# A change to a kernel

A Trainium2 kernel in raw Bass. Each change is traced through the code before it is run; then its result is given, and at the end why.

## The inputs

From the reference program:

~~~python
kernel_name = 'mk_gps_d1_gnn_r8_e12f5e'
~~~

The reference program's inputs, by name, type and shape:

~~~text
x: float32 [1250, 512]
src: int32 [41250]
dst: int32 [41250]
L0_gnn_W_self: float32 [512, 512]
L0_gnn_W_neigh: float32 [512, 512]
L0_gnn_b: float32 [512]
L0_mix_W_qkv: float32 [1536, 512]
L0_mix_b_qkv: float32 [1536]
L0_mix_W_out: float32 [512, 512]
L0_mix_b_out: float32 [512]
L0_ffn_router_w1: float32 [128, 512]
L0_ffn_router_b1: float32 [128]
L0_ffn_router_w2: float32 [8, 128]
L0_ffn_router_b2: float32 [8]
L0_ffn_norm_s_w: float32 [512]
L0_ffn_norm_s_b: float32 [512]
L0_ffn_norm_t_w: float32 [512]
L0_ffn_norm_t_b: float32 [512]
L0_ffn_sp_in_w: float32 [4, 1536, 512]
L0_ffn_sp_in_b: float32 [4, 1536]
L0_ffn_sp_out_w: float32 [4, 512, 512]
L0_ffn_sp_out_b: float32 [4, 512]
L0_ffn_tq_w: float32 [4, 512, 512]
L0_ffn_tq_b: float32 [4, 512]
L0_ffn_tk_w: float32 [4, 512, 512]
L0_ffn_tk_b: float32 [4, 512]
L0_ffn_tv_w: float32 [4, 512, 512]
L0_ffn_tv_b: float32 [4, 512]
L0_ffn_tp_w: float32 [4, 512, 512]
L0_ffn_tp_b: float32 [4, 512]
L0_ffn_cross_in_w: float32 [1536, 512]
L0_ffn_cross_in_b: float32 [1536]
L0_ffn_cross_out_w: float32 [512, 512]
L0_ffn_cross_out_b: float32 [512]
L0_ffn_norm_mlp_w: float32 [512]
L0_ffn_norm_mlp_b: float32 [512]
L0_ffn_mlp_w1: float32 [2048, 512]
L0_ffn_mlp_b1: float32 [2048]
L0_ffn_mlp_w2: float32 [512, 2048]
L0_ffn_mlp_b2: float32 [512]
~~~

## The kernel

This version passes the check below. Parts that the changes do not touch are left out, as marked.

~~~python
import numpy as np
from contextlib import ExitStack
import concourse.bass as bass
from concourse import mybir
F32 = mybir.dt.float32
F32R = mybir.dt.float32r
F16 = mybir.dt.float16
BF16 = mybir.dt.bfloat16
I32 = mybir.dt.int32
ACT = mybir.ActivationFunctionType
ALU = mybir.AluOpType
AX = mybir.AxisListType
NODES, D, HEADS, EXPERTS = 1250, 512, 8, 4
HD = D // HEADS
SCALE = HD ** -0.5
TOK = 125
NT = NODES // TOK
FB = D // 128
NP = 418
TP = 3 * NP
# ... lines 21 to 23 left out
NCH = EDGES // (ET * CH)
EPC = ET * CH
WIN = 32
NW = 40
# ... lines 28 to 31 left out
EPS = 1e-5
MLPQ = 4
BLK = FB * 128
V_GNN, V_MIX, V_MIXO = 0, 4, 16
V_SW, V_SB, V_TW, V_TB = 20, 24, 28, 32
V_CIN, V_COUT, V_MW, V_MB, V_M1, V_M2, V_R1 = 36, 48, 52, 56, 60, 76, 80
NVEC = 81
def slots_of(lengths):
    out = []
# ... lines 41 to 47 stand in the diff
        if SLOTS[k - d] == SLOTS[k]:
            return d
    return None
def since_in_loop(base, length, passes, r):
# ... lines 52 to 58 stand in the diff
AGG_OF, AGG_BANK = [0, 2, 3, 4], [0, 0, 3, 0]
RING = 4
OUT_BANK = 4
T_BANK, T_BANKS = 5, 3
AHEAD = 3
def score_plan(causal):
    plan, at = [], 1
    for n in range(2 * NT):
# ... lines 67 to 80 left out
        at = (at + count) % RING
# ... lines 82 to 84 left out
    for bank, first, n in pieces:
# ... lines 86 to 90 left out
def build(nc, A, out):
    ctx = ExitStack()
    with ctx:
        def sem(name):
            return ctx.enter_context(nc.semaphore(name))
        place = {"end": -(-nc.sbuf_base // 64) * 64}
        def sb(name, shape, dt, pos=None):
            pos = place["end"] if pos is None else pos
            size = 2 if dt in (F16, BF16) else 4
            for s in shape[1:]:
                size *= s
            place["end"] = pos + -(-size // 64) * 64
            assert place["end"] <= nc.sbuf_usable_end, name
            return nc.alloc_sbuf_tensor_at(name, shape, dt, offset=pos)
        ident = sb("ident", [128, 128], F32)
        identb = sb("identb", [128, 128], BF16)
        causal_mask = sb("causal_mask", [TOK, 3 * TOK], BF16)
        vecs = sb("vecs", [128, NVEC], F32)
# ... lines 109 to 112 left out
        w_raw = sb("w_raw", [128, 3, BLK], F32)
        w_hi = sb("w_hi", [128, 3, BLK], F32R)
        w_lo = sb("w_lo", [128, 3, BLK], F32R)
        xa_at = place["end"]
        xa_hi = sb("xa_hi", [128, FB, TP], F32R)
        xa_lo = sb("xa_lo", [128, FB, TP], F32R)
        xb_at = place["end"]
        xb_hi = sb("xb_hi", [128, FB, TP], F32R)
        xb_lo = sb("xb_lo", [128, FB, TP], F32R)
        feat_at = place["end"]
        feat = sb("feat", [128, FB, TP], F32)
        work_at = place["end"]
        tok_a = sb("tok_a", [TOK, NT, D], F32, work_at)
# ... lines 126 to 163 left out
        tok_b = sb("tok_b", [TOK, NT, D], F32, tok_b_at)
# ... lines 165 to 171 left out
        mean_col = sb("mean_col", [TOK, 1], F32)
        pooled = sb("pooled", [128, FB], F32)
        route = sb("route", [1, 64], F32)
# ... lines 175 to 181 stand in the diff
        q_stack = sb("q_stack", [128, 2, TP], F32R, work_at)
        k_hi = sb("k_hi", [128, 2, TP], F32R)
        k_lo = sb("k_lo", [128, 2, TP], F32R)
        v_feat = sb("v_feat", [128, TP], F32)
        v_tok = sb("v_tok", [TOK, NT, 2, 128], F32R)
        probs = sb("probs", [TOK, PROBS, NODES], F32)
        pt_hi = sb("pt_hi", [TOK, PT, 4 * TOK], F32R)
# ... lines 189 to 194 stand in the diff
        d_xt = nc.dram_tensor("d_xt", [2, 128, FB, TP], F32, kind="Internal").ap()
        s_const = sem("s_const")
        s_constv = sem("s_constv")
# ... lines 198 to 201 left out
        s_w_raw = [sem(f"s_w_raw{i}") for i in range(3)]
        s_w_split = sem("s_w_split")
        s_w_hi = sem("s_w_hi")
        s_w_used = sem("s_w_used")
        s_tr = sem("s_tr")
# ... lines 207 to 211 left out
        s_tmp = sem("s_tmp")
# ... lines 213 to 236 left out
        s_mixout = sem("s_mixout")
        s_x1 = sem("s_x1")
        s_st = sem("s_st")
# ... lines 240 to 246 stand in the diff
        s_route = sem("s_route")
        s_route_act = sem("s_route_act")
        s_ld_ev = sem("s_ld_ev")
# ... lines 250 to 268 left out
        s_o_half = sem("s_o_half")
        s_o = sem("s_o")
        s_xc_hi = sem("s_xc_hi")
# ... lines 272 to 295 stand in the diff
        NBATCH = [2 * sum(g + 1 if c else 5 for g in range(5)) for _, _, c in ATT]
        DELAY = [1, 0, 1]
        DELAY_DVE = [0, 0, 0]
# ... lines 299 to 351 left out
        def _(sp):
# ... lines 353 to 357 left out
            def weights(k, slot, ago, source):
                if ago is not None:
                    sp.wait_ge(s_w_split, k - ago + 1)
                sp.dma_start(w_raw[:, slot, :], source).then_inc(s_w_raw[slot], 16)
            def block_of(name, index):
                return A[name][bass.ds(index, 1), :, :].rearrange("o p n -> (o p) n")
# ... lines 364 to 386 left out
            for a, (name, base, _) in enumerate(ATT):
# ... lines 388 to 399 left out
                if a == 0:
                    sp.wait_ge(s_tr_act, 24)
                    sp.wait_ge(s_tmp, 24)
                    sp.dma_start(d_xt[0], f32(xb_hi[:, :, :])).then_inc(s_xt_st, 16)
                    sp.dma_start(d_xt[1], f32(xb_lo[:, :, :])).then_inc(s_xt_st, 16)
# ... lines 405 to 408 left out
                for j in range(4):
                    k = base + 12 + j
                    weights(k, SLOTS[k], since(k), block_of("w_" + name, first + 12 + j))
                if a == 0:
                    sp.wait_ge(s_w_used, base + 12)
# ... lines 414 to 432 stand in the diff
            pool.memset(ident[:, :], 0.0).then_inc(s_const, 1)
            pool.wait_ge(s_const, 1)
            pool.affine_select(out=ident[:, :], in_=ident[:, :], compare_op=ALU.not_equal, fill=1.0, base=0,
# ... lines 436 to 444 left out
            def carry_wait(column=20):
                return pool.tensor_tensor(pool_tick[:, column:column + 1], pool_tick[:, 21:22], pool_tick[:, 22:23], ALU.add)
            pool.memset(pool_tick[:, :], 0.0).then_inc(s_const, 1)
            pool.wait_ge(s_const, 9)
            def split(k, slot, ago, count):
                pool.wait_ge(s_w_raw[slot], 16 * count)
                if ago is not None:
                    pool.wait_ge(s_w_used, k - ago + 1)
                carry_wait()
# ... lines 454 to 459 stand in the diff
            def split_at(k):
                split(k, SLOTS[k], since(k), nth(k))
            def split_loop(base, length, i, r):
                per_pass = sum(x % 3 == r % 3 for x in range(length))
                split(base + length * i + r, r % 3, since_in_loop(base, length, 4, r), nth(base + r) + per_pass * i)
# ... lines 465 to 471 left out
            pool.wait_ge(s_x1, NT)
            pool.memset(mean_col[:, :], 1.0 / NODES).then_inc(s_const, 1)
            pool.iota(expert_no_i[:, :], [[0, 2], [1, EXPERTS]], base=-100, channel_multiplier=0).then_inc(s_const, 1)
            for a, (_, base, causal) in enumerate(ATT):
# ... lines 476 to 478 left out
                def prob(n, i):
                    pool.wait_ge(s_recip, 20 * (4 * a + i) + n + 1)
                    carry_wait(n)
                    p = probs[:, n % PROBS, 0:plan[n][0]]
                    pool.tensor_scalar(p, p, stats[:, n % PROBS, 7:8], 1.0, ALU.mult, ALU.mult).then_inc(s_prob, 1)
                with pool.Fori(0, 3) as i:
                    for n in range(10):
                        prob(n, i)
                    for r in range(3):
                        split_loop(base, 3, i + 1, r)
                    for n in range(10, 20):
                        prob(n, i)
# ... lines 491 to 503 stand in the diff
            flat = lambda ap: ap.rearrange("p (a n) -> p a n", a=3)
            act.wait_ge(s_constv, 2)
            def ln_root(n):
                act.wait_ge(s_ln, 8 * n + 3)
                act.activation(ln_r[:, 1, :], ln_r[:, 0, :], ACT.Sqrt).then_inc(s_ln_sqrt, 1)
            def banks_to_feature(base, targets):
                m = base
                for t0, nt in TB:
                    for f in range(FB):
                        act.wait_ge(s_tr, m + 1)
                        for x, (dst, sc, bi) in enumerate(targets):
                            o = dst[:, f, t0 * TOK:(t0 + nt) * TOK]
                            src = ps[:, 6 + m % 2, 0:nt * TOK]
                            if sc is None:
                                ins = act.activation(o, src, ACT.Copy)
                            else:
                                ins = act.activation(o, src, ACT.Identity, scale=vecs[:, sc + f:sc + f + 1],
                                                     bias=vecs[:, bi + f:bi + f + 1])
                        ins.then_inc(s_tr_act, 1)
                        m += 1
            ln_root(0)
            banks_to_feature(0, [(xa_hi, None, None)])
            act.activation(small[:, 6:7], small[:, 5:6], ACT.Copy).then_inc(s_win_free, 2)
# ... lines 527 to 542 left out
            with act.Fori(0, 4) as i:
                def mix_in(dst, bank, r, s):
                    act.wait_ge(s_w_used, W_MIX + 3 * i + (r + 1))
                    act.activation(flat(dst[:, :]), wide(bank), ACT.Identity,
                                   bias=vecs[:, bass.ds(V_MIX + 4 * r + i, 1)]).then_inc(s, 1)
# ... lines 548 to 568 left out
            for a, (name, base, causal) in enumerate(ATT):
# ... lines 570 to 574 left out
                with act.Fori(0, 4) as i:
                    P = 4 * a + i
                    act.wait_ge(s_w_used, base + 3 * i + 1)
                    for h in range(2):
                        lo = 64 * h
                        act.activation(flat(k_hi[lo:lo + 64, h, :]), ps[lo:lo + 64, 0:3, 0:NP], ACT.Identity,
                                       bias=bias[lo:lo + 64, bass.ds(b0 + i, 1)]).then_inc(s_k_hi, 1)
                    act.wait_ge(s_w_used, base + 3 * i + 2)
                    for h in range(2):
                        lo = 64 * h
                        act.activation(flat(q_stack[lo:lo + 64, h, :]), ps[lo:lo + 64, 3:6, 0:NP], ACT.Identity,
                                       bias=bias[lo:lo + 64, bass.ds(b0 + 4 + i, 1)]).then_inc(s_q_hi, 1)
# ... lines 587 to 594 left out
                    def half_out(g):
# ... lines 596 to 600 left out
                        act.activation(o_half[64 * h:64 * h + 64, :], ps[64 * (1 - h):64 * (1 - h) + 64, OUT_BANK, 0:2 * TOK],
                                       ACT.Copy).then_inc(s_o_half, 1)
                    act.wait_ge(s_w_used, base + 3 * i + 3)
                    v_bias = bias[:, bass.ds(b0 + 8 + i, 1)]
                    act.activation(v_feat[:, 2 * NP:TP], ps[:, 0, 0:NP], ACT.Identity, bias=v_bias)
                    act.activation(v_feat[:, 0:2 * NP].rearrange("p (a n) -> p a n", a=2), ps[:, 6:8, 0:NP],
                                   ACT.Identity, bias=v_bias).then_inc(s_v, 1)
# ... lines 608 to 618 left out
                    for what, m, g, b in order_behind(a, DELAY[a]):
                        if what == "s":
                            exps(m)
                        if what == "t":
                            act.wait_ge(s_pt, BASE_B[a] + nb * i + (m + 1))
                            if m >= PT:
                                act.wait_ge(s_pv, BASE_B[a] + nb * i + (m - PT + 1))
                            act.activation(pt_hi[:, m % PT, :], ps[0:TOK, T_BANK + m % T_BANKS, 0:4 * TOK], ACT.Copy)\
# ... lines 627 to 634 stand in the diff
                        act.wait_ge(s_xt_st, 32)
                        act.wait_ge(s_w_used, base + 12 + j + 1)
                        act.activation(flat(xb_hi[:, j, :]), wide(3 * (j % 2)), ACT.Identity,
                                       bias=sp_vecs[:, 12 + j:13 + j]).then_inc(s_pj_a, 1)
# ... lines 639 to 663 stand in the diff
            flat = lambda ap: ap.rearrange("p (a n) -> p a n", a=3)
            dve.memset(f32(xa_hi[:, :, NODES:TP]), 0.0)
            dve.memset(f32(xa_lo[:, :, NODES:TP]), 0.0)
            dve.memset(small[:, :], 0.0).then_inc(s_constv, 1)
            dve.wait_ge(s_const, 2)
            dve.tensor_copy(identb[:, :], ident[:, :]).then_inc(s_constv, 1)
            def norm(n, src, dst):
                for t in range(NT):
                    ins = dve.bn_stats(ln_stats[:, t, :], src[:, t, :])
                ins.then_inc(s_ln, 1)
                dve.wait_ge(s_ln, 8 * n + 1)
                for t in range(NT):
                    ins = dve.bn_aggr(ln_mv[:, t, :], ln_stats[:, t, :])
                ins.then_inc(s_ln, 1)
                dve.wait_ge(s_ln, 8 * n + 2)
                v, r, q, h = (ln_r[:, x, :] for x in range(4))
                dve.tensor_scalar(v, ln_mv[:, :, 1], EPS, None, ALU.add).then_inc(s_ln, 1)
                dve.wait_ge(s_ln_sqrt, n + 1)
                dve.reciprocal(q, r).then_inc(s_ln, 1)
                dve.wait_ge(s_ln, 8 * n + 4)
                dve.tensor_tensor(h, q, q, ALU.mult).then_inc(s_ln, 1)
                dve.wait_ge(s_ln, 8 * n + 5)
                dve.tensor_tensor(h, h, v, ALU.mult).then_inc(s_ln, 1)
                dve.wait_ge(s_ln, 8 * n + 6)
                dve.tensor_scalar(h, h, -0.5, 1.5, ALU.mult, ALU.add).then_inc(s_ln, 1)
                dve.wait_ge(s_ln, 8 * n + 7)
                dve.tensor_tensor(r, q, h, ALU.mult).then_inc(s_ln, 1)
                dve.wait_ge(s_ln, 8 * n + 8)
                for t in range(NT):
                    dve.tensor_scalar(dst[:, t, :], src[:, t, :], ln_mv[:, t, 0:1], ln_r[:, 1, t:t + 1],
                                      ALU.subtract, ALU.mult).then_inc(s_ln_done, 1)
            def banks_to_feature(base, targets):
                m = base
                for t0, nt in TB:
                    for f in range(FB):
                        dve.wait_ge(s_tr_act, m - GAP[base] + 1)
                        span = slice(t0 * TOK, (t0 + nt) * TOK)
                        src = ps[:, 6 + m % 2, 0:nt * TOK]
                        if targets[0][2] is None:
# ... lines 703 to 709 stand in the diff
                                ins = dve.tensor_scalar(norm_tmp[:, x, 0:nt * TOK], src, vecs[:, sc + f:sc + f + 1],
                                                        vecs[:, bi + f:bi + f + 1], ALU.mult, ALU.add)
                            ins.then_inc(s_tr_dve, 1)
                            dve.wait_ge(s_tr_dve, m - GAP[base] + 1)
                            for x, (hi, lo, sc, bi) in enumerate(targets):
                                ins = dve.tensor_tensor(lo[:, f, span], norm_tmp[:, x, 0:nt * TOK], f32(hi[:, f, span]),
                                                        ALU.subtract)
                                ins.then_inc(s_tmp, 1)
                        m += 1
# ... lines 719 to 865 left out
            for a, (name, base, causal) in enumerate(ATT):
# ... lines 867 to 871 left out
                with dve.Fori(0, 4) as i:
# ... lines 873 to 924 left out
                    for what, m, g, b in order_behind(a, DELAY_DVE[a]):
# ... lines 926 to 928 left out
                        if what == "t":
# ... lines 930 to 936 left out
                            dve.tensor_tensor(pt_lo[:, m % PT, :], ps[0:TOK, T_BANK + m % T_BANKS, 0:4 * TOK],
                                              f32(pt_hi[:, m % PT, :]), ALU.subtract).then_inc(s_pt_lo, 1)
                        if what == "o":
# ... lines 940 to 945 stand in the diff
                        .then_inc(s_xc_lo, 1)
                for j in range(FB):
                    bank = wide(3 * (j % 2))
                    if name == "sp":
                        dve.wait_ge(s_pj_a, j + 1)
                        dve.scalar_tensor_tensor(flat(xb_lo[:, j, :]), bank, sp_vecs[:, 12 + j:13 + j],
                                                 flat(f32(xb_hi[:, j, :])), ALU.add, ALU.subtract).then_inc(s_pj_d, 1)
                    if name == "tp":
                        dve.wait_ge(s_w_used, base + 12 + j + 1)
                        if j:
                            dve.wait_ge(s_pj_d, 4 + 3 * j)
                        dve.scalar_tensor_tensor(flat(proj_tmp[:, :]), bank, tp_vecs[:, 12 + j:13 + j],
                                                 flat(f32(xa_hi[:, j, :])), ALU.add, ALU.add).then_inc(s_pj_d, 1)
                        dve.wait_ge(s_pj_d, 4 + 3 * j + 1)
                        dve.tensor_tensor(proj_tmp[:, :], proj_tmp[:, :], f32(xa_lo[:, j, :]), ALU.add).then_inc(s_pj_d, 1)
# ... lines 961 to 992 stand in the diff
                pe.wait_ge(s_w_split, k + 1)
                parts = ((w_hi, x_hi), (w_hi, x_lo), (w_lo, x_hi))
                for c in range(FB):
                    for n, (w, x) in enumerate(parts):
                        for p in range(3):
                            ins = pe.matmul(ps[:, (bank + p) % 8, 0:NP], w[:, slot, 128 * c:128 * c + 128],
                                            x[:, c, NP * p:NP * p + NP], start=(first and c == 0 and n == 0),
                                            stop=(last and c == FB - 1 and n == 2))
                ins.then_inc(s_w_used, 1)
            def to_feature(base, norm_no, src):
                m = base
                for t0, nt in TB:
                    pe.wait_ge(s_ln_done, NT * norm_no + t0 + nt)
                    for f in range(FB):
                        if m - base >= 2:
                            pe.wait_ge(s_tr_dve, TRD[base] + (m - base) - 1)
                        for t in range(nt):
                            ins = pe.transpose(ps[:, 6 + m % 2, t * TOK:(t + 1) * TOK],
                                               src[:, t0 + t, 128 * f:128 * f + 128], ident[0:TOK, 0:TOK])
                        ins.then_inc(s_tr, 1)
                        m += 1
            def to_nodes(base, readers, read_base):
                for t in range(NT):
                    if t >= 2:
                        pe.wait_ge(readers, read_base + t - 1)
                    for f in range(FB):
                        ins = pe.transpose(ps[0:TOK, 6 + t % 2, 128 * f:128 * f + 128],
                                           feat[:, f, t * TOK:(t + 1) * TOK], ident[:, :])
                    ins.then_inc(s_tr, 1)
# ... lines 1022 to 1136 left out
            for a, (name, base, causal) in enumerate(ATT):
# ... lines 1138 to 1147 left out
                with pe.Fori(0, 4) as i:
# ... lines 1149 to 1188 left out
                    for what, m, g, b in order(a):
# ... lines 1190 to 1202 left out
                        if what == "p":
                            pe.wait_ge(s_pt_lo, BASE_B[a] + nb * i + (m + 1))
                            if b == 0 and g >= 1:
                                pe.wait_ge(s_o, 10 * P + g)
                            for x in range(2):
                                kt = 2 * b + x
                                for part in (pt_hi, pt_lo):
                                    ins = pe.matmul(ps[:, OUT_BANK, 0:2 * TOK], v_tok[:, kt, g // 5, :],
                                                    part[:, m % PT, 2 * TOK * x:2 * TOK * (x + 1)],
                                                    start=(kt == 0 and part is pt_hi),
# ... lines 1213 to 1247 stand in the diff
    g = {k: np.asarray(v) for k, v in inputs.items()}
    def blocks(w):
        o, n = w.shape[-2:]
        w = w.reshape(-1, o // 128, 128, n // 512, 4, 128)
        return w.transpose(0, 1, 3, 5, 4, 2)
    def flat(b):
        return np.ascontiguousarray(b).reshape(-1, 128, BLK)
    def columns(v):
        return np.swapaxes(v.reshape(v.shape[:-1] + (-1, 128)), -1, -2)
    def kqv(w):
        q, k, v = np.split(w, 3, axis=-2)
        return np.concatenate([k, q, v], axis=-2)
    def kqv_b(v):
# ... lines 1261 to 1268 stand in the diff
        "x": np.ascontiguousarray(g["x"]),
        "src": np.ascontiguousarray(g["src"]),
        "dst": np.ascontiguousarray(g["dst"]),
        "w_gnn": flat(np.stack([blocks(g["L0_gnn_W_self"])[0, :, 0], blocks(g["L0_gnn_W_neigh"])[0, :, 0]], axis=1)),
# ... lines 1273 to 1280 stand in the diff
            g[p + "norm_mlp_w"], g[p + "norm_mlp_b"], g[p + "mlp_b1"], g[p + "mlp_b2"], g[p + "router_b1"])], axis=1)),
        "v_sp": np.ascontiguousarray(np.concatenate([columns(kqv_b(g[p + "sp_in_b"])), columns(g[p + "sp_out_b"])], axis=2)),
        "v_tp": np.ascontiguousarray(np.concatenate([columns(g[p + n]) for n in ("tk_b", "tq_b", "tv_b", "tp_b")], axis=2)),
# ... lines 1284 to 1294 left out
~~~

## The check

Each version is built for the chip and then run in the instruction-level simulator with its race detector on. The run must end, and the outputs must be finite and agree with the reference within bounds. A version can fail by a data race, a semaphore race, a deadlock, NaN or inf, wrong values, a read of memory that it has not written, or a refusal by the build. The simulator fills memory that was never written with NaN and refuses most reads of bytes that still belong to an earlier tile. The race detector takes semaphore waits and drains, with what follows from them, as order. Queue order serves between TensorE's matmuls and transposes, except in the row-tile case below; on another engine it does not order a compute instruction's write after an earlier compute instruction's read, whatever the distance. It also counts as data races, when nothing orders them, two engines on one PSUM bank and 32-partition quadrant, reads included; two matmuls from different row tiles of one tiling mode into one bank and quadrant; and two Pool instructions in which different Q7 cores both read or both write the same 16 partitions, the cores being counted from each operand's start partition. A wait on an engine's compute instruction covers its earlier compute instructions. Most reads of SBUF or PSUM bytes last written under another tensor's name are refused, padding included.

## Change 1, to the kernel above

~~~diff
--- before.py
+++ after.py
@@ -41,7 +41,7 @@
     for n in lengths:
         out += [r % 3 for r in range(n)]
     return out
-STRETCH = [8] + [3] * 4 + [4] + ([3] * 4 + [4]) * 3 + [8] * 4
+STRETCH = [8] + [3] * 4 + [4] + ([3] * 4 + [4]) * 3
 SLOTS = slots_of(STRETCH)
 def since(k):
     for d in range(1, k + 1):
@@ -52,7 +52,11 @@
     return min(since(base + length * i + r) for i in range(passes))
 W_GNN, W_MIX, W_MIXO = 0, 8, 20
 W_SP, W_TP, W_CR, W_MLP = 24, 40, 56, 72
-assert len(SLOTS) == W_MLP + 32
+assert len(SLOTS) == W_MLP
+MLP_ORDER = [("up", 0), ("up", 1), ("down", 0), ("up", 2), ("down", 1), ("up", 3), ("down", 2), ("down", 3)]
+MLP_BLOCKS = [(kind, i, r) for kind, i in MLP_ORDER for r in range(4)]
+def block_no(kind, i, r):
+    return MLP_BLOCKS.index((kind, i, r))
 PROBS, PT = 5, 4
 ROUTE_STEPS = 10
 EDGE_KEYS, EDGE_INSIDE, EDGE_BOUNDS, EDGE_DONE = 9, 21, 25, 28
@@ -175,7 +179,6 @@
         expert_no = sb("expert_no", [1, 2 * EXPERTS], F32)
         expert_no_i = sb("expert_no_i", [1, 2 * EXPERTS], I32)
         route_i = sb("route_i", [1, 2], I32)
-        mlp_tmp = sb("mlp_tmp", [128, 2, TP], F32)
         xc_hi = sb("xc_hi", [128, FB, TP], F32R, work_at)
         xc_lo = sb("xc_lo", [128, FB, TP], F32R)
         proj_tmp = sb("proj_tmp", [128, TP], F32)
@@ -189,6 +192,31 @@
         pt_lo = sb("pt_lo", [TOK, PT, 4 * TOK], F32R)
         o_half = sb("o_half", [128, 2 * TOK], F32)
         stats = sb("stats", [TOK, PROBS, 8], F32)
+        oc_hi = sb("oc_hi", [128, FB, TP], F32R, xa_at)
+        oc_lo = sb("oc_lo", [128, FB, TP], F32R)
+        wout_hi = sb("wout_hi", [128, FB, D], F32R, xb_at)
+        wout_lo = sb("wout_lo", [128, FB, D], F32R)
+        tok_z = sb("tok_z", [TOK, NT, D], F32)
+        bias_out = sb("bias_out", [TOK, D], F32)
+        assert place["end"] <= feat_at
+        h2_hi = sb("h2_hi", [128, FB, TP], F32R, work_at)
+        h2_lo = sb("h2_lo", [128, FB, TP], F32R)
+        down_hi = sb("down_hi", [128, FB, D], F32R)
+        down_lo = sb("down_lo", [128, FB, D], F32R)
+        bend = sb("bend", [128, 4, 4 * TOK], F32)
+        x1_back = sb("x1_back", [TOK, 4, D], F32)
+        bias_down = sb("bias_down", [TOK, D], F32)
+        mlp_tmp = sb("mlp_tmp", [128, 2, TP], F32)
+        end_stats = sb("end_stats", [TOK, NT, 6], F32)
+        end_mv = sb("end_mv", [TOK, NT, 2], F32)
+        end_r = sb("end_r", [TOK, 4, NT], F32)
+        last_hi = sb("last_hi", [128, FB, D], F32R, work_at)
+        last_lo = sb("last_lo", [128, FB, D], F32R)
+        tok_x = sb("tok_x", [TOK, NT, D], F32, feat_at)
+        assert place["end"] <= work_at + 4 * FB * TP
+        hid_hi = [sb(f"hid_hi{x}", [128, FB, TP], F32R, at) for x, at in ((0, xa_at), (1, xb_at))]
+        hid_lo = [sb(f"hid_lo{x}", [128, FB, TP], F32R, at + 4 * FB * TP) for x, at in ((0, xa_at), (1, xb_at))]
+        down_w = lambda i: (down_hi, down_lo) if i < 3 else (last_hi, last_lo)
         ps = ctx.enter_context(nc.psum_tensor("ps", [128, 8, 512], F32))
         d_x1 = nc.dram_tensor("d_x1", [TOK, NT, D], F32, kind="Internal").ap()
         d_xn = nc.dram_tensor("d_xn", [TOK, NT, D], F32, kind="Internal").ap()
@@ -240,7 +268,6 @@
         s_st_xn = sem("s_st_xn")
         s_x_again = sem("s_x_again")
         s_xn_back = sem("s_xn_back")
-        s_x1_back = sem("s_x1_back")
         s_xt_st = sem("s_xt_st")
         s_xt_ld = sem("s_xt_ld")
         s_pool_mm = sem("s_pool_mm")
@@ -272,24 +299,38 @@
         s_xc_lo = sem("s_xc_lo")
         s_pj_a = sem("s_pj_a")
         s_pj_d = sem("s_pj_d")
-        s_zero = sem("s_zero")
-        s_b2 = sem("s_b2")
+        s_oc_hi = sem("s_oc_hi")
+        s_oc_lo = sem("s_oc_lo")
+        s_ld_bias = sem("s_ld_bias")
+        s_ld_down = sem("s_ld_down")
+        s_resid = sem("s_resid")
+        s_proj = sem("s_proj")
+        s_sum = sem("s_sum")
+        s_end = sem("s_end")
+        s_end_sqrt = sem("s_end_sqrt")
+        s_z = sem("s_z")
+        s_z_tr = sem("s_z_tr")
+        s_bend = sem("s_bend")
+        s_h2_hi = sem("s_h2_hi")
+        s_h2 = sem("s_h2")
+        s_x1_back = [sem(f"s_x1_back{x}") for x in range(2)]
+        s_base = sem("s_base")
+        s_m_raw = [sem(f"s_m_raw{x}") for x in range(3)]
+        s_m_hi = sem("s_m_hi")
+        s_m_split = sem("s_m_split")
+        s_up = sem("s_up")
+        s_down = sem("s_down")
         s_gelu = sem("s_gelu")
         s_hid_hi = sem("s_hid_hi")
         s_hid = sem("s_hid")
         s_acc = sem("s_acc")
-        s_sum2 = sem("s_sum2")
-        s_final = sem("s_final")
         s_out = sem("s_out")
         f32 = lambda ap: ap.bitcast(F32)
         TR1 = 12
         TR2 = TR1 + NT
         TR3 = TR2 + 12
-        TR4 = TR3 + NT
-        TR5 = TR4 + 12
-        TR6 = TR5 + NT
-        GAP = {0: 0, TR2: NT, TR4: 2 * NT}
-        TRD = {0: 0, TR2: 12, TR4: 24}
+        GAP = {0: 0, TR2: NT}
+        TRD = {0: 0, TR2: 12}
         TB = [(0, 4), (4, 4), (8, 2)]
         ATT = [
             ("sp", W_SP, False), ("tp", W_TP, True), ("cr", W_CR, False)]
@@ -414,19 +455,36 @@
                     sp.wait_ge(s_xt_st, 32)
                     sp.dma_start(f32(xa_hi[:, :, :]), d_xt[0]).then_inc(s_xt_ld, 16)
                     sp.dma_start(f32(xa_lo[:, :, :]), d_xt[1]).then_inc(s_xt_ld, 16)
-            sp.wait_ge(s_w_used, W_MLP)
+            sp.wait_ge(s_w_used, W_CR + 12)
             sp.wait_ge(s_st_xn, 16)
-            sp.dma_start(tok_b[:, :, :], d_xn).then_inc(s_xn_back, 16)
-            with sp.Fori(0, MLPQ) as i:
-                for r in range(8):
-                    weights(W_MLP + 8 * i + r, r % 3, since_in_loop(W_MLP, 8, 4, r), block_of("w_mlp", 8 * i + r))
-            sp.wait_ge(s_tr, TR5)
+            sp.dma_start(tok_z[:, :, :], d_xn).then_inc(s_xn_back, 16)
+            sp.dma_start(bias_out[:, :], A["bias_out"]).then_inc(s_ld_bias, 16)
+            def mlp_weights(n):
+                if n < 3:
+                    sp.wait_ge(s_w_split, W_CR + 16)
+                else:
+                    sp.wait_ge(s_m_split, n - 2)
+                sp.dma_start(w_raw[:, n % 3, :], block_of("w_mlp", n)).then_inc(s_m_raw[n % 3], 16)
+            for n in range(3):
+                mlp_weights(n)
+            sp.wait_ge(s_oc_lo, 3)
             sp.wait_ge(s_st, 16)
-            sp.dma_start(tok_b[:, :, :], d_x1).then_inc(s_x1_back, 16)
+            sp.dma_start(bias_down[:, :], A["bias_down"]).then_inc(s_ld_down, 16)
+            for x in range(2):
+                sp.dma_start(x1_back[:, 2 * x:2 * x + 2, :], d_x1[:, 2 * x:2 * x + 2, :]).then_inc(s_x1_back[x], 16)
+            for n in range(3, 8):
+                mlp_weights(n)
+                if n < 6:
+                    x = n - 1
+                    sp.wait_ge(s_base, 4 * (x - 1))
+                    sp.dma_start(x1_back[:, x % 2 * 2:x % 2 * 2 + 2, :], d_x1[:, 2 * x:2 * x + 2, :])\
+                        .then_inc(s_x1_back[x % 2], 16)
+            for n in range(8, len(MLP_BLOCKS)):
+                mlp_weights(n)
             out_dram = out.rearrange("(t p) d -> p t d", p=TOK)
             for t in range(0, NT, 2):
-                sp.wait_ge(s_final, t + 2)
-                sp.dma_start(out_dram[:, t:t + 2, :], tok_b[:, t:t + 2, :]).then_inc(s_out, 16)
+                sp.wait_ge(s_acc, 3 * NT + t + 2)
+                sp.dma_start(out_dram[:, t:t + 2, :], tok_x[:, t:t + 2, :]).then_inc(s_out, 16)
             sp.wait_ge(s_out, 16 * NT // 2)
         @block.gpsimd
         def _(pool):
@@ -454,6 +512,15 @@
                 pool.tensor_copy(w_hi[:, slot, :], w_raw[:, slot, :]).then_inc(s_w_hi, 1)
                 pool.wait_ge(s_w_hi, k + 1)
                 pool.tensor_tensor(w_lo[:, slot, :], w_raw[:, slot, :], f32(w_hi[:, slot, :]), ALU.subtract)\
+                    .then_inc(s_w_split, 1)
+            def split_out(j):
+                k = W_CR + 12 + j
+                pool.wait_ge(s_w_raw[SLOTS[k]], 16 * nth(k))
+                pool.wait_ge(s_w_used, W_CR + 12)
+                carry_wait()
+                pool.tensor_copy(wout_hi[:, j, :], w_raw[:, SLOTS[k], :]).then_inc(s_w_hi, 1)
+                pool.wait_ge(s_w_hi, k + 1)
+                pool.tensor_tensor(wout_lo[:, j, :], w_raw[:, SLOTS[k], :], f32(wout_hi[:, j, :]), ALU.subtract)\
                     .then_inc(s_w_split, 1)
             def nth(k):
                 return SLOTS[:k + 1].count(SLOTS[k])
@@ -491,13 +558,50 @@
                 for n in range(10):
                     prob(n, 3)
                 for j in range(3):
-                    split_at(base + 12 + j)
+                    split_out(j) if a == 2 else split_at(base + 12 + j)
                 for n in range(10, 20):
                     prob(n, 3)
-                split_at(base + 15)
-            with pool.Fori(0, MLPQ) as i:
-                for r in range(8):
-                    split_loop(W_MLP, 8, i, r)
+                split_out(3) if a == 2 else split_at(base + 15)
+            pool.wait_ge(s_xn_back, 16)
+            pool.wait_ge(s_ld_bias, 16)
+            for t in range(NT):
+                pool.tensor_tensor(tok_z[:, t, :], tok_z[:, t, :], bias_out[:, :], ALU.add).then_inc(s_resid, 1)
+            def split_mlp(n):
+                kind, i, r = MLP_BLOCKS[n]
+                pool.wait_ge(s_m_raw[n % 3], 16 * (n // 3 + 1))
+                if kind == "up":
+                    q = 4 * i + r
+                    hi, lo = w_hi[:, q % 3, :], w_lo[:, q % 3, :]
+                    if q >= 3:
+                        pool.wait_ge(s_up, q - 2)
+                else:
+                    hi, lo = (w[:, r, :] for w in down_w(i))
+                    if r == 0 and i in (1, 2):
+                        pool.wait_ge(s_down, NT * i)
+                    if r == 0 and i == 3:
+                        pool.wait_ge(s_up, 16)
+                pool.tensor_copy(hi, w_raw[:, n % 3, :]).then_inc(s_m_hi, 1)
+                pool.wait_ge(s_m_hi, n + 1)
+                pool.tensor_tensor(lo, w_raw[:, n % 3, :], f32(hi), ALU.subtract).then_inc(s_m_split, 1)
+            for n in range(3):
+                split_mlp(n)
+            for m in range(12):
+                t0, nt = TB[m // FB]
+                span = slice(t0 * TOK, (t0 + nt) * TOK)
+                pool.wait_ge(s_bend, m + 1)
+                pool.tensor_copy(h2_hi[:, m % FB, span], bend[:, m % 4, 0:nt * TOK]).then_inc(s_h2_hi, 1)
+            pool.wait_ge(s_ld_down, 16)
+            for n in range(3, 8):
+                split_mlp(n)
+                for t in (2 * n - 6, 2 * n - 5):
+                    x = t // 2
+                    pool.wait_ge(s_x1_back[x % 2], 16 * (x // 2 + 1))
+                    pool.wait_ge(s_z, t + 1)
+                    pool.tensor_tensor(tok_x[:, t, :], tok_x[:, t, :], x1_back[:, t % 4, :], ALU.add).then_inc(s_base, 1)
+                    pool.wait_ge(s_base, 2 * t + 1)
+                    pool.tensor_tensor(tok_x[:, t, :], tok_x[:, t, :], bias_down[:, :], ALU.add).then_inc(s_base, 1)
+            for n in range(8, len(MLP_BLOCKS)):
+                split_mlp(n)
         @block.scalar
         def _(act):
             wide = lambda b: ps[:, b:b + 3, 0:NP]
@@ -627,8 +731,13 @@
                                 .then_inc(s_pt_hi, 1)
                         if what == "o":
                             half_out(g)
+                act.wait_ge(s_o, 40 * (a + 1))
+                if name == "cr":
+                    for p in range(3):
+                        act.activation(oc_hi[:, :, NP * p:NP * p + NP], feat[:, :, NP * p:NP * p + NP], ACT.Copy)\
+                            .then_inc(s_oc_hi, 1)
+                    continue
                 for j in range(FB):
-                    act.wait_ge(s_o, 40 * (a + 1))
                     act.activation(xc_hi[:, j, :], feat[:, j, :], ACT.Copy).then_inc(s_xc_hi, 1)
                 for j in range(FB):
                     if name == "sp":
@@ -639,25 +748,32 @@
                     elif name == "tp":
                         act.wait_ge(s_pj_d, 4 + 3 * j + 2)
                         act.activation(xa_hi[:, j, :], proj_tmp[:, :], ACT.Copy).then_inc(s_pj_a, 1)
-                    else:
-                        act.wait_ge(s_w_used, base + 12 + j + 1)
-                        act.wait_ge(s_xc_lo, 4 * (a + 1))
-                        act.activation(flat(feat[:, j, :]), wide(3 * (j % 2)), ACT.Identity,
-                                       bias=vecs[:, V_COUT + j:V_COUT + j + 1]).then_inc(s_pj_a, 1)
-            ln_root(3)
-            banks_to_feature(TR4, [(xa_hi, V_MW, V_MB)])
-            act.wait_ge(s_zero, 1)
-            for j in range(FB):
-                act.activation(feat[:, j, :], feat[:, j, :], ACT.Identity, bias=vecs[:, V_M2 + j:V_M2 + j + 1])\
-                    .then_inc(s_b2, 1)
-            with act.Fori(0, MLPQ) as i:
-                for r in range(4):
-                    act.wait_ge(s_w_used, W_MLP + 8 * i + (r + 1))
-                    if r >= 2:
-                        act.wait_ge(s_hid, 4 * i + (r - 1))
-                    act.activation(flat(mlp_tmp[:, r % 2, :]), wide(3 * (r % 2)), ACT.Gelu,
-                                   bias=vecs[:, bass.ds(V_M1 + 4 * i + r, 1)]).then_inc(s_gelu, 1)
-                act.wait_ge(s_hid, 4 * i + 4)
+            def root(b):
+                t0, nt = TB[b]
+                act.wait_ge(s_end, 8 * b + 3)
+                act.activation(end_r[:, 1, t0:t0 + nt], end_r[:, 0, t0:t0 + nt], ACT.Sqrt).then_inc(s_end_sqrt, 1)
+            def bends(b):
+                nt = TB[b][1]
+                for f in range(FB):
+                    m = FB * b + f
+                    act.wait_ge(s_z_tr, m + 1)
+                    if m >= 4:
+                        act.wait_ge(s_h2, m - 3)
+                    act.activation(bend[:, m % 4, 0:nt * TOK], ps[:, 4 + m % 2, 0:nt * TOK], ACT.Identity,
+                                   scale=vecs[:, V_MW + f:V_MW + f + 1], bias=vecs[:, V_MB + f:V_MB + f + 1])\
+                        .then_inc(s_bend, 1)
+            root(0)
+            bends(0)
+            root(1)
+            root(2)
+            bends(1)
+            bends(2)
+            for q in range(4 * MLPQ):
+                act.wait_ge(s_up, q + 1)
+                if q >= 2:
+                    act.wait_ge(s_hid, q - 1)
+                act.activation(flat(mlp_tmp[:, q % 2, :]), wide(3 * (q % 2)), ACT.Gelu,
+                               bias=vecs[:, V_M1 + q:V_M1 + q + 1]).then_inc(s_gelu, 1)
         @block.vector
         def _(dve):
             wide = lambda b: ps[:, b:b + 3, 0:NP]
@@ -703,7 +819,7 @@
                             hi, lo = targets[0][:2]
                             dve.tensor_tensor(lo[:, f, span], src, f32(hi[:, f, span]), ALU.subtract).then_inc(s_tr_dve, 1)
                         else:
-                            written = {TR2: 0, TR4: 24}[base] + len(targets) * (m - base)
+                            written = len(targets) * (m - base)
                             if written:
                                 dve.wait_ge(s_tmp, written)
                             for x, (hi, lo, sc, bi) in enumerate(targets):
@@ -940,6 +1056,13 @@
                             out_tiles(g)
                     while late:
                         recip(late.pop(0)[0])
+                if name == "cr":
+                    for p in range(3):
+                        dve.wait_ge(s_oc_hi, p + 1)
+                        cols = slice(NP * p, NP * p + NP)
+                        dve.tensor_tensor(oc_lo[:, :, cols], feat[:, :, cols], f32(oc_hi[:, :, cols]), ALU.subtract)\
+                            .then_inc(s_oc_lo, 1)
+                    continue
                 for j in range(FB):
                     dve.wait_ge(s_xc_hi, 4 * a + j + 1)
                     dve.tensor_tensor(xc_lo[:, j, :], feat[:, j, :], f32(xc_hi[:, j, :]), ALU.subtract)\
@@ -961,32 +1084,84 @@
                         dve.wait_ge(s_pj_a, 4 + j + 1)
                         dve.tensor_tensor(xa_lo[:, j, :], proj_tmp[:, :], f32(xa_hi[:, j, :]), ALU.subtract)\
                             .then_inc(s_pj_d, 1)
-            dve.wait_ge(s_xn_back, 16)
-            for t in range(NT):
-                dve.wait_ge(s_tr, TR3 + t + 1)
-                dve.tensor_tensor(tok_a[:, t, :], ps[0:TOK, 6 + t % 2, :], tok_b[:, t, :], ALU.add).then_inc(s_x1, 1)
-            dve.memset(feat[:, :, :], 0.0).then_inc(s_zero, 1)
-            dve.wait_ge(s_x1, 2 * NT)
-            norm(3, tok_a, tok_b)
-            banks_to_feature(TR4, [(xa_hi, xa_lo, V_MW, V_MB)])
-            dve.wait_ge(s_b2, FB)
-            with dve.Fori(0, MLPQ) as i:
-                for r in range(4):
-                    dve.wait_ge(s_gelu, 4 * i + (r + 1))
-                    dve.tensor_copy(xb_hi[:, r, :], mlp_tmp[:, r % 2, :]).then_inc(s_hid_hi, 1)
-                    dve.wait_ge(s_hid_hi, 4 * i + (r + 1))
-                    dve.tensor_tensor(xb_lo[:, r, :], mlp_tmp[:, r % 2, :], f32(xb_hi[:, r, :]), ALU.subtract)\
-                        .then_inc(s_hid, 1)
-                for r in range(4):
-                    dve.wait_ge(s_w_used, W_MLP + 8 * i + (4 + r + 1))
-                    f = flat(feat[:, r, :])
-                    dve.tensor_tensor(f, wide(3 * (r % 2)), f, ALU.add).then_inc(s_acc, 1)
-            dve.wait_ge(s_x1_back, 16)
-            for t in range(NT):
-                dve.wait_ge(s_tr, TR5 + t + 1)
-                dve.tensor_tensor(tok_a[:, t, :], ps[0:TOK, 6 + t % 2, :], tok_a[:, t, :], ALU.add).then_inc(s_sum2, 1)
-                dve.wait_ge(s_sum2, t + 1)
-                dve.tensor_tensor(tok_b[:, t, :], tok_a[:, t, :], tok_b[:, t, :], ALU.add).then_inc(s_final, 1)
+            dve.memset(f32(h2_hi[:, :, NODES:TP]), 0.0)
+            dve.memset(f32(h2_lo[:, :, NODES:TP]), 0.0)
+            def summed(t):
+                dve.wait_ge(s_proj, t + 1)
+                dve.wait_ge(s_resid, t + 1)
+                dve.tensor_tensor(tok_x[:, t, :], ps[0:TOK, 6 + t % 2, :], tok_z[:, t, :], ALU.add).then_inc(s_sum, 1)
+                dve.wait_ge(s_sum, t + 1)
+                ins = dve.bn_stats(end_stats[:, t, :], tok_x[:, t, :])
+                if t + 1 in [t0 + nt for t0, nt in TB]:
+                    ins.then_inc(s_end, 1)
+            def spread(b):
+                t0, nt = TB[b]
+                dve.wait_ge(s_end, 8 * b + 1)
+                for t in range(t0, t0 + nt):
+                    ins = dve.bn_aggr(end_mv[:, t, :], end_stats[:, t, :])
+                ins.then_inc(s_end, 1)
+                dve.wait_ge(s_end, 8 * b + 2)
+                dve.tensor_scalar(end_r[:, 0, t0:t0 + nt], end_mv[:, t0:t0 + nt, 1], EPS, None, ALU.add).then_inc(s_end, 1)
+            def scaled(b):
+                t0, nt = TB[b]
+                v, r, q, h = (end_r[:, x, t0:t0 + nt] for x in range(4))
+                dve.wait_ge(s_end_sqrt, b + 1)
+                dve.reciprocal(q, r).then_inc(s_end, 1)
+                dve.wait_ge(s_end, 8 * b + 4)
+                dve.tensor_tensor(h, q, q, ALU.mult).then_inc(s_end, 1)
+                dve.wait_ge(s_end, 8 * b + 5)
+                dve.tensor_tensor(h, h, v, ALU.mult).then_inc(s_end, 1)
+                dve.wait_ge(s_end, 8 * b + 6)
+                dve.tensor_scalar(h, h, -0.5, 1.5, ALU.mult, ALU.add).then_inc(s_end, 1)
+                dve.wait_ge(s_end, 8 * b + 7)
+                dve.tensor_tensor(r, q, h, ALU.mult).then_inc(s_end, 1)
+                dve.wait_ge(s_end, 8 * b + 8)
+                for t in range(t0, t0 + nt):
+                    dve.tensor_scalar(tok_z[:, t, :], tok_x[:, t, :], end_mv[:, t, 0:1], end_r[:, 1, t:t + 1],
+                                      ALU.subtract, ALU.mult).then_inc(s_z, 1)
+            def rest(b):
+                t0, nt = TB[b]
+                span = slice(t0 * TOK, (t0 + nt) * TOK)
+                for f in range(FB):
+                    m = FB * b + f
+                    dve.wait_ge(s_h2_hi, m + 1)
+                    dve.tensor_tensor(h2_lo[:, f, span], bend[:, m % 4, 0:nt * TOK], f32(h2_hi[:, f, span]), ALU.subtract)\
+                        .then_inc(s_h2, 1)
+            dve.wait_ge(s_oc_lo, 3)
+            for t in range(4):
+                summed(t)
+            spread(0)
+            summed(4)
+            scaled(0)
+            for t in range(5, 8):
+                summed(t)
+            spread(1)
+            summed(8)
+            scaled(1)
+            summed(9)
+            spread(2)
+            rest(0)
+            scaled(2)
+            rest(1)
+            rest(2)
+            for kind, i in MLP_ORDER:
+                if kind == "up":
+                    for r in range(4):
+                        q = 4 * i + r
+                        if r == 0 and i >= 2:
+                            dve.wait_ge(s_down, NT * (i - 1))
+                        dve.wait_ge(s_gelu, q + 1)
+                        dve.tensor_copy(hid_hi[i % 2][:, r, :], mlp_tmp[:, q % 2, :]).then_inc(s_hid_hi, 1)
+                        dve.wait_ge(s_hid_hi, q + 1)
+                        dve.tensor_tensor(hid_lo[i % 2][:, r, :], mlp_tmp[:, q % 2, :], f32(hid_hi[i % 2][:, r, :]),
+                                          ALU.subtract).then_inc(s_hid, 1)
+                else:
+                    for t in range(NT):
+                        dve.wait_ge(s_down, NT * i + t + 1)
+                        if i == 0:
+                            dve.wait_ge(s_base, 2 * t + 2)
+                        dve.tensor_tensor(tok_x[:, t, :], ps[0:TOK, 6 + t % 2, :], tok_x[:, t, :], ALU.add)\
+                            .then_inc(s_acc, 1)
         @block.tensor
         def _(pe):
             def linear(k, slot, x_hi, x_lo, bank, first=True, last=True):
@@ -1213,35 +1388,86 @@
                                                     stop=(kt == kts - 1 and part is pt_lo))
                             ins.then_inc(s_pv, 1)
                     pe.wait_ge(s_o, 10 * P + 10)
+                if name == "cr":
+                    break
                 pe.wait_ge(s_xc_lo, 4 * (a + 1))
                 for j in range(FB):
                     if j >= 2:
                         if name == "sp":
                             pe.wait_ge(s_pj_d, j - 1)
-                        elif name == "tp":
+                        else:
                             pe.wait_ge(s_pj_d, 4 + 3 * (j - 2) + 1)
+                    linear(base + 12 + j, SLOTS[base + 12 + j], xc_hi, xc_lo, 3 * (j % 2))
+            def rows_by(bank, x_hi, x_lo, t, hi, lo):
+                for c in range(FB):
+                    for n, (x, w) in enumerate(((x_hi, hi), (x_hi, lo), (x_lo, hi))):
+                        ins = pe.matmul(ps[0:TOK, bank, :], x[:, c, t * TOK:(t + 1) * TOK], w[:, c, :],
+                                        start=(c == 0 and n == 0), stop=(c == FB - 1 and n == 2))
+                return ins
+            def proj(t):
+                if t in (0, 3, 6):
+                    pe.wait_ge(s_oc_lo, t // 3 + 1)
+                if t >= 2:
+                    pe.wait_ge(s_sum, t - 1)
+                rows_by(6 + t % 2, oc_hi, oc_lo, t, wout_hi, wout_lo).then_inc(s_proj, 1)
+            def turn(b):
+                t0, nt = TB[b]
+                pe.wait_ge(s_z, t0 + nt)
+                for f in range(FB):
+                    m = FB * b + f
+                    if m >= 2:
+                        pe.wait_ge(s_bend, m - 1)
+                    for t in range(nt):
+                        ins = pe.transpose(ps[:, 4 + m % 2, t * TOK:(t + 1) * TOK], tok_z[:, t0 + t, 128 * f:128 * f + 128],
+                                           ident[0:TOK, 0:TOK])
+                    ins.then_inc(s_z_tr, 1)
+            def up(q, p):
+                for c in range(FB):
+                    for n, (w, x) in enumerate(((w_hi, h2_hi), (w_hi, h2_lo), (w_lo, h2_hi))):
+                        ins = pe.matmul(ps[:, 3 * (q % 2) + p, 0:NP], w[:, q % 3, 128 * c:128 * c + 128],
+                                        x[:, c, NP * p:NP * p + NP], start=(c == 0 and n == 0),
+                                        stop=(c == FB - 1 and n == 2))
+                return ins
+            pe.wait_ge(s_w_split, W_CR + 16)
+            for t in range(7):
+                proj(t)
+            turn(0)
+            for t in range(7, NT):
+                proj(t)
+            turn(1)
+            pe.wait_ge(s_m_split, 2)
+            pe.wait_ge(s_h2, 4)
+            up(0, 0)
+            up(1, 0)
+            turn(2)
+            pe.wait_ge(s_h2, 8)
+            up(0, 1)
+            pe.wait_ge(s_bend, 12)
+            up(1, 1)
+            pe.wait_ge(s_h2, 12)
+            up(0, 2).then_inc(s_up, 1)
+            up(1, 2).then_inc(s_up, 1)
+            for kind, i in MLP_ORDER:
+                if kind == "up":
+                    for r in range(4):
+                        q = 4 * i + r
+                        if q < 2:
+                            continue
+                        pe.wait_ge(s_m_split, block_no(kind, i, r) + 1)
+                        pe.wait_ge(s_gelu, q - 1)
+                        for p in range(3):
+                            ins = up(q, p)
+                        ins.then_inc(s_up, 1)
+                else:
+                    pe.wait_ge(s_m_split, block_no(kind, i, 3) + 1)
+                    pe.wait_ge(s_hid, 4 * i + 4)
+                    for t in range(NT):
+                        u = NT * i + t
+                        if u >= 2:
+                            pe.wait_ge(s_acc, u - 1)
                         else:
-                            pe.wait_ge(s_pj_a, 8 + j - 1)
-                    linear(base + 12 + j, SLOTS[base + 12 + j], xc_hi, xc_lo, 3 * (j % 2))
-            pe.wait_ge(s_pj_a, 12)
-            to_nodes(TR3, s_x1, NT)
-            to_feature(TR4, 3, tok_b)
-            pe.wait_ge(s_tmp, 36)
-            with pe.Fori(0, MLPQ) as i:
-                for r in range(4):
-                    if r >= 2:
-                        pe.wait_ge(s_gelu, 4 * i + (r - 1))
-                    linear(W_MLP + 8 * i + r, r % 3, xa_hi, xa_lo, 3 * (r % 2))
-                for r in range(4):
-                    if r < 2:
-                        pe.wait_ge(s_gelu, 4 * i + (r + 3))
-                    else:
-                        pe.wait_ge(s_acc, 4 * i + (r - 1))
-                    if r == 0:
-                        pe.wait_ge(s_hid, 4 * i + 4)
-                    linear(W_MLP + 8 * i + 4 + r, (4 + r) % 3, xb_hi, xb_lo, 3 * (r % 2))
-                pe.wait_ge(s_acc, 4 * i + 4)
-            to_nodes(TR5, s_sum2, 0)
+                            pe.wait_ge(s_sum, NT)
+                        rows_by(6 + t % 2, hid_hi[i % 2], hid_lo[i % 2], t, *down_w(i)).then_inc(s_down, 1)
 def kernel(**inputs):
     import concourse.bacc as bacc
     from concourse.bass_utils import run_bass_kernel_spmd
@@ -1261,8 +1487,10 @@
         q, k, w = np.split(v, 3, axis=-1)
         return np.concatenate([k, q, w], axis=-1)
     p = "L0_ffn_"
-    w1 = blocks(g[p + "mlp_w1"])[0, :, 0].reshape(MLPQ, 4, 128, 4, 128)
-    w2 = blocks(g[p + "mlp_w2"])[0].transpose(1, 0, 2, 3, 4)
+    w1 = blocks(g[p + "mlp_w1"])[0, :, 0].reshape(4 * MLPQ, 128, BLK)
+    w2 = g[p + "mlp_w2"].T.reshape(4 * MLPQ, 128, D)
+    w_mlp = np.stack([(w1 if kind == "up" else w2)[4 * i + r] for kind, i, r in MLP_BLOCKS])
+    across = lambda v: np.ascontiguousarray(np.broadcast_to(v, (TOK, D)))
     experts = lambda qkv, o: np.ascontiguousarray(np.concatenate([qkv, o], axis=1)).reshape(-1, 128, BLK)
     e4 = lambda w: blocks(w).reshape(EXPERTS, -1, 128, BLK)
     arrays = {
@@ -1273,8 +1501,10 @@
         "w_mix": flat(blocks(np.concatenate([kqv(g["L0_mix_W_qkv"]), g["L0_mix_W_out"]]))),
         "w_sp": experts(e4(kqv(g[p + "sp_in_w"])), e4(g[p + "sp_out_w"])),
         "w_tp": experts(e4(np.concatenate([g[p + "tk_w"], g[p + "tq_w"], g[p + "tv_w"]], axis=1)), e4(g[p + "tp_w"])),
-        "w_cr": flat(blocks(np.concatenate([kqv(g[p + "cross_in_w"]), g[p + "cross_out_w"]]))),
-        "w_mlp": flat(np.concatenate([w1, w2], axis=1)),
+        "w_cr": np.concatenate([flat(blocks(kqv(g[p + "cross_in_w"]))), g[p + "cross_out_w"].T.reshape(FB, 128, D)]),
+        "w_mlp": w_mlp,
+        "bias_out": across(g[p + "cross_out_b"]),
+        "bias_down": across(g[p + "mlp_b2"]),
         "vecs": np.ascontiguousarray(np.concatenate([columns(v) for v in (
             g["L0_gnn_b"], kqv_b(g["L0_mix_b_qkv"]), g["L0_mix_b_out"], g[p + "norm_s_w"], g[p + "norm_s_b"],
             g[p + "norm_t_w"], g[p + "norm_t_b"], kqv_b(g[p + "cross_in_b"]), g[p + "cross_out_b"],
~~~

### Trace

1. The hunks in order.
   - `STRETCH` loses the MLP; `MLP_ORDER`, `MLP_BLOCKS` and `block_no` are added.
   - SBUF: `mlp_tmp` moves. New names are placed at `xa_at`, `xb_at`, `work_at` and `feat_at` (`oc_*`, `wout_*`, `tok_z`, `h2_*`, `down_*`, `bend`, `x1_back`, `last_*`, `tok_x`, `hid_*`).
   - Semaphores: `s_zero`, `s_b2`, `s_sum2` and `s_final` go; `s_oc_*`, `s_proj`, `s_sum`, `s_end`, `s_z`, `s_bend`, `s_h2`, `s_base`, `s_m_*`, `s_up`, `s_down` come. The TR4 to TR6 bases go.
   - SP: new loads, a 32-block weight stream on `w_raw`, stores from `tok_x`.
   - Pool: `split_out`, the residual plus bias, `split_mlp`, the `h2_hi` copies, the additions into `tok_x`.
   - ACT: `oc_hi`, `root`, `bends`, gelu into `mlp_tmp`.
   - DVE: `oc_lo`, `summed`, `spread`, `scaled`, `rest`, the hidden split, accumulation.
   - PE: `proj` and down on banks 6 and 7, `turn` on banks 4 and 5, `up` on banks 0 to 5.
   - Host: new weight layouts and broadcast biases.

2. Weight stream. Block n uses slot n%3. For n<3 SP waits `s_w_split` at `W_CR + 16` = 72, so all earlier raw blocks have been read. For n=3 it waits `s_m_split >= 1`, so block 0 is split; for n=31 it waits 29, so block 28 is split, and 28%3 = 31%3 = 1. Each raw semaphore has one load in flight. The Pool waits 16*(n//3+1), giving 16 at n=0 and 176 at n=31. This closes.

3. `split_mlp` for up blocks: q=3 waits `s_up >= 1` and reuses slot 0; q=15 waits 13, so q=12 has been used. The first three blocks write w_hi slots 0 to 2, last read by the cross inputs. Before them `split_out` waited `s_w_used >= W_CR + 12` = 68. This closes.

4. PSUM in the up path. `up(0,0)` writes bank 0 and `up(1,0)` bank 3. `turn(2)` writes banks 4 and 5, with m=8 waiting `s_bend >= 7`. `up(1,1)` writes bank 4 only after `s_bend >= 12`, so ACT has finished both turn banks. q=2 waits `s_gelu >= 1` and q=15 waits 14. Down and `proj` share banks 6 and 7: u=0 waits `s_sum >= 10`, u=2 waits `s_acc >= 1`, u=39 waits 38. Each reader has left its bank.

5. Hidden halves. i=2 rewrites half 0 after `s_down >= 10`, i=3 rewrites half 1 after 20. `hid_hi1` covers `wout_*` and `tok_z`. Its first write follows gelu 5, which follows `turn(2)`, the last read of `tok_z`. No fault here.

6. Space at `xb_at`: wout 8192+8192, `tok_z` 10*512*4 = 20480, `bias_out` 2048, in all 38912 bytes. Two x tensors take 4*1254*4 = 20064 each, padded to 20096, so 40192 are available. The assertion holds. SP's `tok_z` load comes after `s_w_used >= 68`, which follows the readers of `xb` in the cross inputs.

7. Space at `feat_at`. `feat = sb("feat", [128, FB, TP], F32)` is followed at once by `work_at = place["end"]`. `feat` has 20064 bytes, padded to 20096, so `work_at` = `feat_at` + 20096. `tok_x = sb("tok_x", [TOK, NT, D], F32, feat_at)` has 20480 bytes and ends at `work_at` + 384. Does the assertion stop that? It is `place["end"] <= work_at + 4 * FB * TP`, that is 384 <= 20064, and it holds. So the last 96 floats of `tok_x[:, 9, :]` (columns 416 to 511) are the bytes of `h2_hi[:, 0, 0:96]` on partitions 0 to 124, since `h2_hi` starts at `work_at`. `last_hi` shares them too.

8. Are the two uses kept apart in time? `h2_hi[:, 0, 0:500]` is written by the Pool at m=0, after `s_bend >= 1`. Backwards: `s_bend` 1 comes from ACT after `s_z_tr >= 1`, PE's `turn(0)` needs `s_z >= 4`, and DVE's `scaled(0)` stands after `summed(4)`. So the Pool copy is ordered only behind tile 4 and `scaled(0)`. `summed(9)` writes `tok_x[:, 9, :]` after `s_proj >= 10` and `s_resid >= 10`. PE's `proj(7)` to `proj(9)` wait for `s_sum` 6 to 8 and `s_oc_lo`, and none of them waits for the Pool's h2 copy.

9. Could another wait join them? DVE's first wait on `s_h2_hi` is in `rest(0)`, issued after `summed(9)` and `spread(2)`. `scaled(1)` waits for `s_end_sqrt >= 2`, which ACT's `root(1)` gives after `bends(0)`. ACT's `bends(0)` for m=0 to 3 waits only on `s_z_tr`, since `if m >= 4` guards the `s_h2` wait. So DVE at `summed(9)` knows that ACT has bent m=0, but not that the Pool has copied it. `s_resid` was incremented by the Pool before that copy. In the other direction, the Pool's copy at m=0 waits for nothing after `summed(9)`. Two writes to the same bytes by DVE and Pool stand unordered.

10. What follows under either order? If the Pool writes first, `summed(9)` lands over `h2_hi`, and `rest(0)` reads `h2_hi` bytes last written as `tok_x`. If DVE writes first, the Pool lands over `tok_x`, and `scaled(2)`, issued after `rest(0)`, reads those bytes as `tok_x`. A foreign read follows both ways, but the unordered pair of writes precedes it.

11. Later uses meet the same bytes. Down 0 of tile 9 accumulates into `tok_x[:, 9, :]`, while later `up` matmuls still read `h2_hi`. `last_hi` is written by the Pool after `s_up >= 16` and is covered by the same overlap.

12. Layout of the new products. `w2` is `.T.reshape(16, 128, 512)`, rows being input features, and hidden block r of group i is row block 4*i+r. `rows_by` contracts c over `hid[:, c]` with `w[:, c, :]`, which agrees. `x1_back`: x=2 waits `s_base >= 4`, which covers tiles 0 and 1. No value or count fault shows there.

13. Weighing. Weight stream, PSUM banks and matmul layout close. The 384-byte overrun of `tok_x` into `h2_hi` does not: DVE's `summed(9)` and the Pool's copy at m=0 have no wait between them. The race stands ahead of the refused read that either order brings. The forecast is a data race, with the refused read as the second choice.

Verdict before the run: it fails with a data race (chance of passing: 4 in 100).

### Result

The version failed with a data race.

~~~text
RaceCondition: Single-core race (core 0)
WRITE(tok_x_146) without proper synchronization with prior op WRITE(h2_hi_133) which is Pool instruction #729, but this WRITE is only synchronized with Pool instructions through #722.
Prior Instruction I-1590 :  PL TensorCopy wait:S[s_bend]>=1 out=[dt.float32r@h2_hi_133_set:[[5016, 128], [1, 500]]] in=[dt.float32@bend_137_set:[[2000, 128], [1, 500]]]  update:S[s_h2_hi]++1
Current Instruction I-6291 : DVE TensorTensor wait:S[s_resid]>=10 out=[dt.float32@tok_x_146_set+4608:[[5120, 125], [1, 512]]] in=[dt.float32@ps_set+3584:[[4096, 125], [1, 512]], dt.float32@tok_z_131_set+4608:[[5120, 125], [1, 512]]] op=AluOpType.add  update:S[s_sum]++1
~~~

## Trying a fix

Step 7 found it: the DVE write to `tok_x_146_set+4608` is `summed(9)`, and Pool instruction #729 is the m=0 copy into `h2_hi_133`; they share 384 bytes. The tensors at `work_at` must start behind `tok_x`, `last_hi` included, and the assertion must test that boundary.

~~~diff
--- before.py
+++ after.py
@@ -200,5 +200,6 @@
         bias_out = sb("bias_out", [TOK, D], F32)
         assert place["end"] <= feat_at
-        h2_hi = sb("h2_hi", [128, FB, TP], F32R, work_at)
+        h2_at = feat_at + 4 * NT * D
+        h2_hi = sb("h2_hi", [128, FB, TP], F32R, h2_at)
         h2_lo = sb("h2_lo", [128, FB, TP], F32R)
         down_hi = sb("down_hi", [128, FB, D], F32R)
@@ -211,8 +212,8 @@
         end_mv = sb("end_mv", [TOK, NT, 2], F32)
         end_r = sb("end_r", [TOK, 4, NT], F32)
-        last_hi = sb("last_hi", [128, FB, D], F32R, work_at)
+        last_hi = sb("last_hi", [128, FB, D], F32R, h2_at)
         last_lo = sb("last_lo", [128, FB, D], F32R)
         tok_x = sb("tok_x", [TOK, NT, D], F32, feat_at)
-        assert place["end"] <= work_at + 4 * FB * TP
+        assert place["end"] <= h2_at
         hid_hi = [sb(f"hid_hi{x}", [128, FB, TP], F32R, at) for x, at in ((0, xa_at), (1, xb_at))]
         hid_lo = [sb(f"hid_lo{x}", [128, FB, TP], F32R, at + 4 * FB * TP) for x, at in ((0, xa_at), (1, xb_at))]
~~~

`tok_x` now ends exactly at `h2_at`, so neither `h2_hi` nor `last_hi` touches it. The shifted chain through `end_r` ends at `work_at` + 85824, below the attention chain through `stats` at 87680, so space holds. `last_hi` and `last_lo` still fit inside `h2_hi`. The remaining waits recount cleanly; a second fault behind the first, in the long new tail, is the main risk. Chance of passing: 85 in 100.

The patched version passed the check.

The run confirms that moving `h2_hi` and `last_hi` behind `tok_x` removes the race and uncovers no second fault; the patched version was not run on a chip. The patch cures the fault, adds no wait and gives up only 384 bytes per partition. No run tested the `last_hi` move or the new assertion alone. That assertion holds with equality and does not bound `last_lo`, which fits by the forecast's arithmetic.

## Why change 1 failed

The rule, from the check and the message, is that two writes to the same bytes need an order. Before the change only `feat` was printed at `feat_at`, and `work_at` was taken from its padded end, so the allocator itself kept the two regions apart. A chip would be harmed (not run): the Trainium skill's architecture page calls unsynced concurrent access a real hazard, and in either order one live tensor overwrites the other.

The trace in hindsight. The forecast was right. Step 7 decided it, and steps 8 and 9 showed that no wait joins `summed(9)` to the Pool copy. One detail in step 8 is false: "wait for `s_sum` 6 to 8 and `s_oc_lo`". The code has `if t in (0, 3, 6)`, so `proj(7)` to `proj(9)` issue no `s_oc_lo` wait; the last stands in `proj(6)`. Step 5 is also loose in "`hid_hi1` covers `wout_*` and `tok_z`": `hid_hi1` has 20064 bytes, so it covers `wout_*` (16384 bytes) and only the first 3680 bytes of `tok_z`; `hid_lo1` covers the rest. Its conclusion stands, since both are first written behind the fifth gelu. The message confirms the unordered pair of writes. The foreign reads of step 10 and the later overlaps of step 11, including `last_hi`, are absent from the patched version, whose `h2_at` is the end of `tok_x`.

To carry over. When a change places a new tensor by hand over an old one's address, compare its padded size with the old one's and with the start of the next live tensor, and read what the assertion really bounds: one that grants a whole tensor of slack does not keep the two apart.
